# A change to a kernel

A Trainium2 kernel in raw Bass. Each change is traced through the code before it is run; then its result is given, and at the end why.

## The kernel

This version passes the check below. Parts that the changes do not touch are left out, as marked.

~~~python
import concourse.bass as bass
from concourse import mybir
from contextlib import ExitStack
P = 128
EPS = 1e-05
HALF_RANGE = 2048
ALU = mybir.AluOpType
ACT = mybir.ActivationFunctionType
AX = mybir.AxisListType
F32 = mybir.dt.float32
F16 = mybir.dt.float16
I32 = mybir.dt.int32
# ... lines 13 to 17 left out
def offsets(table):
    at, out = 0, {}
# ... lines 20 to 23 left out
def gated_blocks_kernel(nc, A, out):
    B, N, D = A["x"].shape
    NC, DC = 32, 96
    K = N // P
    T = B * K
    J = B * NC
    X = 8
    H1, HD = 8, 64
    C1 = H1 * HD // P
    F1 = 512
    M1 = F1 // P
    TS = T + X - 1
    S = TS * P
# ... lines 37 to 40 left out
    SC0, SC1 = float(D) ** -0.5, float(HD) ** -0.5
    assert S <= HALF_RANGE
    with ExitStack() as ctx:
        def sb(name, shape, dt=F32):
            return ctx.enter_context(nc.sbuf_tensor(name, shape, dt))
        bank = [ctx.enter_context(nc.psum_tensor(f"bank{i}", [P, 512], F32)) for i in range(8)]
# ... lines 47 to 50 left out
        def E(name, rows=P):
            a, b = eo[name]
            return early[0:rows, a:b]
        def Lt(name, rows=P):
            a, b = lo_[name]
# ... lines 56 to 62 stand in the diff
        st = sb("stats", [P, T, 6])
        mv = sb("mean_var", [P, T, 2])
        va = sb("var_eps", [P, T])
# ... lines 66 to 74 stand in the diff
        cva = sb("ctx_var_eps", [J, 1])
        crs = sb("ctx_rstd", [J, 1])
        c2T = sb("ctx_normT", [DC, J])
# ... lines 78 to 99 stand in the diff
        pr = sb("probs", [P, 2, 512])
        pTh = sb("probsT_hi", [P, 2, 512], F16)
        pTl = sb("probsT_lo", [P, 2, 512], F16)
        mx = sb("row_max", [P, 2, 16])
        sm = sb("row_sum", [P, 2, 16])
        ri = sb("row_inv", [P, 2, 16])
        w0 = sb("w0", [P, 2, X * P])
        w0h = sb("w0_hi", [P, 2, X * P], F16)
        w0l = sb("w0_lo", [P, 2, X * P], F16)
        w1 = sb("w1", [P, 2, X * F1])
        w1h = sb("w1_hi", [P, 2, X * F1], F16)
        w1l = sb("w1_lo", [P, 2, X * F1], F16)
# ... lines 112 to 118 left out
        yg = sb("expert_out", [P, 2, 512])
        lg = sb("logits", [P, T, X])
# ... lines 121 to 126 left out
        gt = sb("expert_gate", [P, T, X])
        zs = sb("denom", [P, T])
# ... lines 129 to 136 left out
        base = sb("base", [P, X])
# ... lines 138 to 145 left out
        iotas = sb("slot_row", [P, S], F16)
        slotc = sb("slot_col", [P, TS])
        zh = sb("z_hi", [P, T, D], F16)
# ... lines 149 to 153 left out
        made = {}
        def s(name):
            if name not in made:
                made[name] = ctx.enter_context(nc.semaphore(name))
            return made[name]
# ... lines 159 to 161 left out
        def half(t, b):
            return t[:, b * K:(b + 1) * K]
# ... lines 164 to 170 stand in the diff
        def on_pool(g, k):
            return k in ((), (), (1, 3, 5, 7), (1, 3, 5, 6, 7), range(T))[g]
# ... lines 173 to 177 left out
        def gather_onehot(eng, g, k):
            a, b = slots(g)
            return eng.tensor_scalar(G[:, k, a:b], iotas[:, a:b], pos[:, k:k + 1], None, ALU.is_equal)
# ... lines 181 to 186 stand in the diff
            sp.dma_start(half(x, 0), tok(A["x"], 0)).then_inc(s("x_in0"), 16)
            sp.dma_start(early[:, eo["wk0"][0]:], A["early"][:, eo["wk0"][0]:]).then_inc(s("weights0_in"), 16)
            sp.dma_start(half(x, 1), tok(A["x"], 1)).then_inc(s("x_in1"), 16)
            sp.dma_start(w0[:, :, :], A["w0"]).then_inc(s("w0_in"), 16)
            sp.dma_start(lay1[:, :, :], A["attn1"]).then_inc(s("attn1_in"), 16)
            sp.dma_start(late[:, :], A["late"]).then_inc(s("late_in"), 16)
            for i in range(2):
                sp.dma_start(w1[:, i, :], A["w1"][:, i, :]).then_inc(s(f"w1_in{i}"), 16)
            sp.dma_start(b12f[:, :], A["b12"]).then_inc(s("b12_in"), 16)
            for b in range(B):
                sp.wait_ge(s("x4"), b + 1)
                sp.dma_start(tok(out, b), half(x, b)).then_inc(s("stored"), 16)
            sp.wait_ge(s("stored"), 16 * B)
# ... lines 200 to 252 stand in the diff
            pool.wait_ge(s("pos"), 1)
            pool.wait_ge(s("w1_lo"), W1S)
# ... lines 255 to 259 left out
        def _(act):
            a = nc.scalar
            act.wait_ge(s("early_in"), 16)
            a.activation(tg[:, :], E("gates"), ACT.Tanh).then_inc(s("tanh"), 1)
# ... lines 264 to 322 stand in the diff
                act.wait_ge(s("gather_ps"), g + 1)
                if g >= 2:
                    act.wait_ge(s("h1_ps"), GROUPS[g - 2][1])
                a.copy(zsh[:, g % 2, 0:b0 - a0], bank[4 + g % 2][:, 0:b0 - a0]).then_inc(s("sorted_hi"), 1)
            sorted_hi(0)
            sorted_hi(1)
            for b in range(B):
                act.wait_ge(s("pos_ps"), b + 1)
                a.copy(posr[:, b * N:(b + 1) * N], bank[b][:, :]).then_inc(s("pos_row"), 1)
            def y1_hi(t):
# ... lines 333 to 335 left out
                a.copy(yhl[:, t % 2, 0, :], y1b[t % 2][:, 0:D]).then_inc(s("y1_hi"), 1)
# ... lines 337 to 347 left out
        def _(pe):
            mm, tr = nc.tensor.matmul, nc.tensor.transpose
            def mm3(out_ap, sh, sl, mh, ml, start=True, stop=True):
                mm(out_ap, sh, mh, start=start, stop=False, skip_group_check=True)
                mm(out_ap, sh, ml, start=False, stop=False, skip_group_check=True)
                return mm(out_ap, sl, mh, start=False, stop=stop, skip_group_check=True)
            pe.wait_ge(s("early_in"), 16)
            pe.wait_ge(s("cz"), 1)
            tr(bank[6][0:DC, 0:J], cz[:, :], ident[0:J, 0:J]).then_inc(s("ctx_tr"), 1)
# ... lines 357 to 359 left out
            mm(bank[7][:, J:2 * J], E("wv0", DC), c2T[:, :], start=True, stop=True).then_inc(s("kv0_ps"), 1)
            def transpose_z(i, b):
                pe.wait_ge(s("z"), i * B + b + 1)
# ... lines 363 to 388 stand in the diff
            for c in range(C1):
                last = mm(bank[4][:, 256 + c * J:256 + (c + 1) * J], lay1[0:DC, 2, c * P:(c + 1) * P], E("ctxT", DC), start=True, stop=True)
            last.then_inc(s("kv1_ps"), 1)
# ... lines 392 to 398 stand in the diff
            pe.wait_ge(s("kv1"), 1)
            for c in range(C1):
                last = mm(bank[5][:, c * P:(c + 1) * P], lay1[:, 0, c * P:(c + 1) * P], kb1[:, c], start=True, stop=True)
            last.then_inc(s("kq1_ps"), 1)
            for b in range(B):
# ... lines 404 to 487 stand in the diff
            for k in range(T):
                n = T - k
# ... lines 490 to 517 left out
            def up1(t):
# ... lines 519 to 524 left out
                for c in range(M1):
                    at = bass.ds(e * F1 + c * P, P)
# ... lines 527 to 531 left out
            def down1(t, e):
# ... lines 533 to 535 left out
                for c in range(M1):
                    at = bass.ds(e * F1 + c * P, P)
# ... lines 538 to 564 left out
        def _(dve):
            v = nc.vector
            step = [0]
            def link(ins):
                step[0] += 1
                ins.then_inc(s("dve_step"), 1)
                dve.wait_ge(s("dve_step"), step[0])
            def stats(i, b):
                for k in range(K):
                    last = v.bn_stats(st[:, b * K + k, :], x[:, b * K + k, :])
                link(last)
                for k in range(K):
                    last = v.bn_aggr(mv[:, b * K + k, :], st[:, b * K + k, :])
                link(last)
                if i == 0:
                    v.tensor_scalar(half(va, b), mv[:, b * K:(b + 1) * K, 1], 1.0 + EPS, EPS * EPS, ALU.mult, ALU.add).then_inc(s("var"), 1)
                else:
                    v.tensor_scalar(half(va, b), mv[:, b * K:(b + 1) * K, 1], EPS, None, ALU.add).then_inc(s("var"), 1)
            def apply(i, b):
                dve.wait_ge(s("rstd"), i * B + b + 1)
                for k in range(K):
                    t = b * K + k
                    last = v.tensor_scalar(z[:, t, :], x[:, t, :], mv[:, t, 0:1], rs[:, t:t + 1], ALU.subtract, ALU.mult)
                last.then_inc(s("z"), 1)
            def zT_lo(i, b):
                dve.wait_ge(s("zT_hi"), i * B + b + 1)
                v.tensor_tensor(zTl[:, b, :], bank[b][:, :], zTh[:, b, :], ALU.subtract).then_inc(s("zT_lo"), 1)
            def split(hi, lo, src):
                link(v.tensor_copy(hi, src))
                return v.tensor_tensor(lo, src, hi, ALU.subtract)
# ... lines 595 to 597 left out
            v.tensor_scalar(cva[:, :], cmv[:, 1:2], EPS, None, ALU.add).then_inc(s("cvar"), 1)
            dve.wait_ge(s("crstd"), 1)
            v.tensor_scalar(cz[:, :], E("ctx", J), cmv[:, 0:1], crs[:, 0:1], ALU.subtract, ALU.mult).then_inc(s("cz"), 1)
            dve.wait_ge(s("x_in0"), 16)
            stats(0, 0)
# ... lines 603 to 683 stand in the diff
                    link(v.tensor_tensor(half(lg, b), ps, Lt("b_gate").unsqueeze(1).to_broadcast(full), ALU.add))
                for k in range(K):
                    last = v.max(m8[:, b * K + k, :], lg[:, b * K + k, :])
                link(last)
                shift = lambda: v.tensor_tensor(half(ls, b), half(lg, b), bc(m8[:, b * K:(b + 1) * K, 0], full), ALU.subtract).then_inc(s("lshift"), 1)
                if i == 0:
                    shift()
                for k in range(K):
                    last = v.max_index(i8[:, b * K + k, :], m8[:, b * K + k, :], lg[:, b * K + k, :])
                link(last)
                which = Lt("iota8").unsqueeze(1).to_broadcast(full)
                if i == 1:
                    v.tensor_tensor(half(oh16, b), which, bc(i8[:, b * K:(b + 1) * K, 0], full), ALU.is_equal).then_inc(s("chosen"), 1)
                    shift()
                last = v.tensor_tensor(half(oh, b), which, bc(i8[:, b * K:(b + 1) * K, 0], full), ALU.is_equal)
                if i == 0:
                    link(v.tensor_tensor(half(oh2, b), which, bc(i8[:, b * K:(b + 1) * K, 1], full), ALU.is_equal))
                    link(v.tensor_tensor(half(oh, b), half(oh, b), half(oh2, b), ALU.add))
            def gate_values(i, b):
                full = [P, K, X]
                dve.wait_ge(s("lexp"), i * B + b + 1)
                link(v.tensor_reduce(half(zs, b), half(ex, b), AX.X, ALU.add))
                link(v.reciprocal(half(zs, b), half(zs, b)))
# ... lines 707 to 713 stand in the diff
                dve.wait_ge(s("h_hi"), u + 1)
                v.scalar_tensor_tensor(hl[:, u % 2, :], bank[2 + u % 2][:, :], 0.0, hh[:, u % 2, :], ALU.max, ALU.subtract).then_inc(s("h_lo"), 1)
# ... lines 716 to 745 stand in the diff
                if u == X + 3:
# ... lines 747 to 787 stand in the diff
            rank = bank[7][:, 128:128 + (T + 1) * X].rearrange("p (t e) -> p t e", e=X)
            link(v.tensor_tensor(cmp[:, :, :], bc(rank[:, T, :], [P, X, 8]), Lt("thresholds").rearrange("p (e j) -> p e j", e=X), ALU.is_gt))
# ... lines 790 to 794 left out
            v.tensor_reduce(pos[:, :], pt8[:, :, :], AX.X, ALU.add).then_inc(s("pos"), 1)
            dve.wait_ge(s("pos"), 1)
            dve.wait_ge(s("iotas"), 1)
# ... lines 798 to 801 left out
            dve.wait_ge(s("w1_lo"), W1S)
# ... lines 803 to 813 left out
            def sorted_lo(g):
                a0, b0 = slots(g)
                dve.wait_ge(s("sorted_hi"), g + 1)
                v.tensor_tensor(zsl[:, g % 2, 0:b0 - a0], bank[4 + g % 2][:, 0:b0 - a0], zsh[:, g % 2, 0:b0 - a0], ALU.subtract).then_inc(s("sorted_lo"), 1)
# ... lines 818 to 849 left out
def kernel(**inputs):
# ... lines 851 to 855 left out
    X, M = 8, 4
    def table(columns, parts):
        at, width = offsets(columns)
        out = np.zeros((P, width), np.float32)
        for name, part in parts.items():
            lo, hi = at[name]
# ... lines 862 to 864 left out
    def rows(v, n=P):
        return np.broadcast_to(v.reshape(1, -1), (n, v.size))
# ... lines 867 to 872 left out
    sent = {
        "x": a["x"],
        "early": table(EARLY, {
            "ident": np.eye(P, dtype=np.float32), "ctx": ctx, "ctxT": ctx.T,
# ... lines 877 to 883 stand in the diff
            "before": p[:, None] < p[None, :], "iota8": rows(np.arange(X)),
            "before8": rows(P * (np.arange(X)[None, :] < np.arange(X)[:, None])),
# ... lines 886 to 911 left out
~~~

## The check

Each version is built for the chip and then run in the instruction-level simulator with its race detector on. The run must end, and the outputs must be finite and agree with the reference within bounds. A version can fail by a data race, a semaphore race, a deadlock, NaN or inf, wrong values, a read of memory that it has not written, or a refusal by the build. The simulator fills memory that was never written with NaN and refuses most reads of bytes that still belong to an earlier tile.

## Change 1, to the kernel above

~~~diff
--- before.py
+++ after.py
@@ -56,7 +56,6 @@
             return late[0:rows, a:b]
         ident = E("ident")
         x = sb("x_res", [P, T, D])
-        xb = sb("x_plus_bias", [P, T, D])
         z = sb("z", [P, T, D])
         zTh = sb("zT_hi", [P, B, N], F16)
         zTl = sb("zT_lo", [P, B, N], F16)
@@ -66,9 +65,9 @@
         rs = sb("rstd", [P, T])
         nhalf = sb("minus_half", [P, T])
         mask4g = sb("mask4g", [P, 4])
-        onesf = sb("ones_row", [1, P], F16)
+        ones_row = sb("ones_row", [1, P], F16)
+        ones_row32 = sb("ones_row32", [1, P])
         tg = sb("tanh_gates", [P, 4])
-        bog = sb("bias_gated", [P, 2, D])
         cz = sb("ctx_norm", [J, DC])
         cst = sb("ctx_stats", [J, 6])
         cmv = sb("ctx_mean_var", [J, 2])
@@ -78,22 +77,17 @@
         kT0 = sb("kT0", [P, J])
         vT0 = sb("vT0", [P, B, 4, NC])
         kq0 = sb("kq0", [D, J])
-        kq0g = sb("kq0g", [D, J])
         kq0h = sb("kq0_hi", [D, J], F16)
         kq0l = sb("kq0_lo", [D, J], F16)
-        c0f = sb("score_bias", [1, J])
         c0h = sb("score_bias_hi", [1, B, 4, NC], F16)
         c0l = sb("score_bias_lo", [1, B, 4, NC], F16)
-        vo0 = sb("vo0", [P, B, 4, D])
         vo0h = sb("vo0_hi", [P, B, 4, D], F16)
         vo0l = sb("vo0_lo", [P, B, 4, D], F16)
         lay1 = sb("attn1_weights", [P, 4, 512])
         kb1 = sb("k_blocks", [P, C1, 2, J])
         vb1 = sb("v_blocks", [P, C1, B, 2, NC])
-        kq1 = sb("kq1", [D, B, H1 * NC])
         kq1h = sb("kq1_hi", [D, B, H1 * NC], F16)
         kq1l = sb("kq1_lo", [D, B, H1 * NC], F16)
-        vo1 = sb("vo1", [P, B, 2, D])
         vo1h = sb("vo1_hi", [P, B, 2, D], F16)
         vo1l = sb("vo1_lo", [P, B, 2, D], F16)
         sd = sb("scores_shifted", [P, 2, 512])
@@ -164,7 +158,7 @@
         def bc(a, shape):
             return a.unsqueeze(len(a.shape)).to_broadcast(shape)
         UW = X * P // 2
-        W1S = 8
+        W1S = 16
         w0f, w0hf, w0lf = (t[:, :, :].rearrange("p a n -> p (a n)") for t in (w0, w0h, w0l))
         w1f, w1hf, w1lf = (t[:, :, :].rearrange("p a n -> p (a n)") for t in (w1, w1h, w1l))
         W1W = 2 * X * F1 // W1S
@@ -181,6 +175,17 @@
         def onehots_made(pool_side, g, k):
             return sum(on_pool(i, j) == pool_side for i in range(g + 1) for j in range(T) if (i, j) <= (g, k))
         h1b, y1b = (bank[2], bank[6]), (bank[3], bank[7])
+        W1EARLY = 6
+        def gated_on_act(u):
+            return u >= X - 1 or u % 2 == 1
+        def gated_count(u):
+            return sum(gated_on_act(i) == gated_on_act(u) for i in range(u + 1))
+        score_bank = (bank[6], bank[6], bank[3], bank[2])
+        probs_bank = (bank[7], bank[7], bank[4], bank[5])
+        out_bank = (bank[0], bank[2], bank[6], bank[7])
+        logit_bank = {(1, 0): bank[6], (1, 1): bank[7], (3, 0): bank[3], (3, 1): bank[2]}
+        def out1_ps(q):
+            return out_bank[q][:, 0:2 * D]
         @block.sync
         def _(sp):
             sp.dma_start(early[:, 0:eo["wk0"][0]], A["early"][:, 0:eo["wk0"][0]]).then_inc(s("early_in"), 16)
@@ -200,53 +205,54 @@
         @block.gpsimd
         def _(pool):
             pool.memset(nhalf[:, :], -0.5).then_inc(s("nhalf"), 1)
-            pool.memset(onesf[:, :], 1.0)
+            pool.memset(ones_row[:, :], 1.0)
+            pool.memset(ones_row32[:, :], 1.0)
             pool.memset(ones16[:, :], 1.0).then_inc(s("ones"), 1)
             pool.wait_ge(s("nhalf"), 1)
             pool.wait_ge(s("cvar"), 1)
             pool.tensor_tensor(crs[:, :], cva[:, :], nhalf[0:J, 0:1], ALU.pow).then_inc(s("crstd"), 1)
+            def slot_numbers(i):
+                w = S // 4
+                return pool.iota(iotas[:, i * w:(i + 1) * w], [[1, w]], base=i * w, channel_multiplier=0, allow_small_or_imprecise_dtypes=True)
             def rstd(i, b):
                 pool.wait_ge(s("var"), i * B + b + 1)
                 pool.tensor_tensor(half(rs, b), half(va, b), half(nhalf, b), ALU.pow).then_inc(s("rstd"), 1)
-            def add_bias(i, b):
-                if i == 0:
-                    pool.wait_ge(s("bias_gated"), 1)
-                pool.tensor_tensor(half(xb, b), half(x, b), bog[:, i].unsqueeze(1).to_broadcast([P, K, D]), ALU.add).then_inc(s("xb"), 1)
             def low_part(dst, src, hi, a, n):
                 return pool.tensor_tensor(dst[:, a:a + n], src[:, a:a + n], hi[:, a:a + n], ALU.subtract)
+            def w1_lo(i):
+                pool.wait_ge(s("w1_hi"), i + 1)
+                low_part(w1lf, w1f, w1hf, i * W1W, W1W).then_inc(s("w1_lo"), 1)
+            slot_numbers(0)
             rstd(0, 0)
+            slot_numbers(1)
+            slot_numbers(2)
             rstd(0, 1)
-            add_bias(0, 0)
-            add_bias(0, 1)
+            slot_numbers(3)
+            pool.iota(slotc[:, :], [[P, TS]], base=0, channel_multiplier=1, allow_small_or_imprecise_dtypes=True).then_inc(s("iotas"), 1)
             for i in range(4):
                 pool.wait_ge(s("w0_hi"), i + 1)
                 low_part(w0lf, w0f, w0hf, i * UW, UW).then_inc(s("w0_lo"), 1)
-            pool.iota(iotas[:, :], [[1, S]], base=0, channel_multiplier=0, allow_small_or_imprecise_dtypes=True)
-            pool.iota(slotc[:, :], [[P, TS]], base=0, channel_multiplier=1, allow_small_or_imprecise_dtypes=True).then_inc(s("iotas"), 1)
             rstd(1, 0)
             rstd(1, 1)
+            for i in range(W1EARLY):
+                w1_lo(i)
             def collect(u):
                 b = u // X
-                pool.wait_ge(s("y_gated"), u + 1)
+                pool.wait_ge(s("y_gated_act" if gated_on_act(u) else "y_gated_dve"), gated_count(u))
                 if u:
                     pool.wait_ge(s("x2"), u)
                 pool.tensor_tensor(half(x, b), half(x, b), yg[:, u % 2, :].rearrange("p (k d) -> p k d", k=K), ALU.add).then_inc(s("x2"), 1)
-            for u in range(X):
-                collect(u)
-            for u in range(X, 2 * X):
+            for u in range(2 * X):
                 collect(u)
                 if u == X + 2:
                     rstd(2, 0)
-                    add_bias(1, 0)
+            w1_lo(W1EARLY)
             rstd(2, 1)
-            add_bias(1, 1)
-            for i in range(W1S):
-                pool.wait_ge(s("w1_hi"), i + 1)
-                low_part(w1lf, w1f, w1hf, i * W1W, W1W).then_inc(s("w1_lo"), 1)
-                if i == 3:
+            for i in range(W1EARLY + 1, W1S):
+                w1_lo(i)
+                if i == W1EARLY + 3:
                     rstd(3, 0)
-                if i == 5:
-                    rstd(3, 1)
+            rstd(3, 1)
             for b in range(B):
                 pool.wait_ge(s("z_hi"), b + 1)
                 pool.tensor_tensor(half(zl, b), half(z, b), half(zh, b), ALU.subtract).then_inc(s("z_lo"), 1)
@@ -264,59 +270,123 @@
             def zT_hi(i, b):
                 act.wait_ge(s("zT_ps"), i * B + b + 1)
                 a.copy(zTh[:, b, :], bank[b][:, :]).then_inc(s("zT_hi"), 1)
-            zT_hi(0, 0)
-            zT_hi(0, 1)
-            act.wait_ge(s("w0_in"), 16)
-            for i in range(4):
+            def hi(dst, src, **kw):
+                return a.activation(dst, src, ACT.Copy, **kw)
+            def w0_hi(i):
+                if i == 0:
+                    act.wait_ge(s("w0_in"), 16)
                 a.copy(w0hf[:, i * UW:(i + 1) * UW], w0f[:, i * UW:(i + 1) * UW]).then_inc(s("w0_hi"), 1)
-                if i < 2:
-                    act.wait_ge(s("shift0"), i + 1)
-                    a.activation(pr[:, i, 0:P], sd[:, i, 0:P], ACT.Exp, scale=SC0).then_inc(s("exp0"), 1)
-            for b in range(B):
+            def w1_hi(i):
+                if i % (W1S // 2) == 0:
+                    act.wait_ge(s(f"w1_in{i // (W1S // 2)}"), 16)
+                a.copy(w1hf[:, i * W1W:(i + 1) * W1W], w1f[:, i * W1W:(i + 1) * W1W]).then_inc(s("w1_hi"), 1)
+            def exp0(b):
+                act.wait_ge(s("shift0"), b + 1)
+                a.activation(pr[:, b, 0:P], sd[:, b, 0:P], ACT.Exp, scale=SC0).then_inc(s("exp0"), 1)
+            def probs0_hi(b):
                 act.wait_ge(s("pT0_ps"), b + 1)
                 a.copy(pTh[:, b, 0:P], bank[2 + b][:, P:2 * P]).then_inc(s("pT0_hi"), 1)
-            zT_hi(1, 0)
             def lexp(i, b):
                 act.wait_ge(s("lshift"), i * B + b + 1)
                 a.activation(half(ex, b), half(ls, b), ACT.Exp).then_inc(s("lexp"), 1)
+            zT_hi(0, 0)
+            act.wait_ge(s("kq0_ps"), 1)
+            a.copy(kq0[:, :], bank[5][:, 0:J]).then_inc(s("kq0"), 1)
+            act.wait_ge(s("c0_ps"), 1)
+            a.copy(c0h[:, :, :, :], bank[7][0:1, 256:256 + J].rearrange("p (b j) -> p b j", b=B).unsqueeze(2).to_broadcast([1, B, 4, NC])).then_inc(s("c0_hi"), 1)
+            act.wait_ge(s("mask_gated"), 1)
+            act.wait_ge(s("vo0_ps"), 1)
+            for k in range(K):
+                last = a.activation(vo0h[:, :, k, :], bank[6][:, 0:B * D].rearrange("p (b d) -> p b d", b=B), ACT.Copy, scale=mask4g[:, k:k + 1])
+            last.then_inc(s("vo0_hi"), 1)
+            zT_hi(0, 1)
+            w0_hi(0)
+            exp0(0)
+            w0_hi(1)
+            exp0(1)
+            w0_hi(2)
+            probs0_hi(0)
+            w0_hi(3)
+            probs0_hi(1)
+            act.wait_ge(s("kv1_ps"), 1)
+            for hd in range(2):
+                a.activation(kb1[:, :, hd, :], bank[4][:, 0:256].rearrange("p (c j) -> p c j", c=C1), ACT.Copy, scale=E("mask2")[:, hd:hd + 1])
+            for hd in range(2):
+                last = a.activation(vb1[:, :, :, hd, :], bank[4][:, 256:512].rearrange("p (c b j) -> p c b j", c=C1, b=B), ACT.Copy, scale=E("mask2")[:, hd:hd + 1])
+            last.then_inc(s("kv1"), 1)
+            w1_hi(0)
+            act.wait_ge(s("kq1_ps"), 1)
+            a.copy(kq1h[:, :, :].rearrange("p b (h j) -> p h b j", h=H1), bank[5][:, :].rearrange("p (h b j) -> p h b j", h=H1, b=B)).then_inc(s("kq1_hi"), 1)
+            act.wait_ge(s("vo1_ps"), 1)
+            a.activation(vo1h[:, :, :, :].rearrange("p b g d -> p (b g d)"), bank[4][:, :], ACT.Copy, scale=tg[:, 1:2]).then_inc(s("vo1_hi"), 1)
+            w1_hi(1)
+            zT_hi(1, 0)
+            w1_hi(2)
+            w1_hi(3)
+            w1_hi(4)
+            w1_hi(5)
             lexp(0, 0)
             def hidden0(u):
                 act.wait_ge(s("h_ps"), u + 1)
                 if u >= 2:
                     act.wait_ge(s("y_ps"), u - 1)
                 a.activation(hh[:, u % 2, :], bank[2 + u % 2][:, :], ACT.Relu).then_inc(s("h_hi"), 1)
-            done = [0]
-            def w1_hi():
-                i = done[0]
-                done[0] += 1
-                if i % 4 == 0:
-                    act.wait_ge(s(f"w1_in{i // 4}"), 16)
-                a.copy(w1hf[:, i * W1W:(i + 1) * W1W], w1f[:, i * W1W:(i + 1) * W1W]).then_inc(s("w1_hi"), 1)
-            for u in range(2 * X):
-                hidden0(u)
-                if u == 1:
-                    zT_hi(1, 1)
-                if u == 3:
-                    lexp(0, 1)
-                if u in (4, 6, 8, 14):
-                    w1_hi()
-                if u == X + 4:
-                    zT_hi(2, 0)
-            for q in range(T // 2):
+            def gated(u):
+                e, b = u % X, u // X
+                act.wait_ge(s("y_ps"), u + 1)
+                if u >= 2:
+                    act.wait_ge(s("x2"), u - 1)
+                act.wait_ge(s("gates_made"), b + 1)
+                for k in range(K):
+                    last = a.activation(yg[:, u % 2, k * D:(k + 1) * D], bank[4 + u % 2][:, k * D:(k + 1) * D], ACT.Copy, scale=gt[:, b * K + k, e:e + 1])
+                last.then_inc(s("y_gated_act"), 1)
+            def exp1(q):
                 act.wait_ge(s("shift1"), q + 1)
                 a.activation(pr[:, q % 2, :], sd[:, q % 2, :], ACT.Exp, scale=SC1).then_inc(s("exp1"), 1)
-                if q == 0:
-                    zT_hi(2, 1)
-                w1_hi()
+            def probs1_hi(q):
                 act.wait_ge(s("pT1_ps"), q + 1)
                 if q >= 2:
                     act.wait_ge(s("o1_ps"), q - 1)
-                a.copy(pTh[:, q % 2, :], bank[4 + q % 2][:, :]).then_inc(s("pT1_hi"), 1)
-            for b in range(B):
-                zT_hi(3, b)
-            for b in range(B):
+                a.copy(pTh[:, q % 2, :], probs_bank[q][:, :]).then_inc(s("pT1_hi"), 1)
+            def z_hi(b):
                 a.copy(half(zh, b), half(z, b)).then_inc(s("z_hi"), 1)
+            hidden0(0)
+            for u in range(2 * X):
+                if u + 1 < 2 * X:
+                    hidden0(u + 1)
+                if gated_on_act(u):
+                    gated(u)
+                if u == 2:
+                    zT_hi(1, 1)
+                if u == 5:
+                    lexp(0, 1)
+                if u in (3, 4):
+                    w1_hi(3 + u)
+                if u == X + 4:
+                    zT_hi(2, 0)
+                if u == X + 6:
+                    exp1(0)
+            w1_hi(8)
+            probs1_hi(0)
+            exp1(1)
+            w1_hi(9)
+            w1_hi(10)
+            w1_hi(11)
+            zT_hi(2, 1)
+            probs1_hi(1)
+            w1_hi(12)
+            w1_hi(13)
+            exp1(2)
+            w1_hi(14)
+            probs1_hi(2)
+            exp1(3)
+            zT_hi(3, 0)
+            w1_hi(15)
+            probs1_hi(3)
+            z_hi(0)
             lexp(1, 0)
+            zT_hi(3, 1)
+            z_hi(1)
             lexp(1, 1)
             def sorted_hi(g):
                 a0, b0 = slots(g)
@@ -363,26 +433,30 @@
                 for k in range(K):
                     last = tr(bank[b][:, k * P:(k + 1) * P], z[:, b * K + k, :], ident[:, :])
                 last.then_inc(s("zT_ps"), 1)
+            def scores0(b):
+                pe.wait_ge(s("zT_lo"), b + 1)
+                pe.wait_ge(s("kq0_lo"), 1)
+                for k in range(K):
+                    mm3(bank[2 + b][:, k * NC:(k + 1) * NC], zTh[:, b, k * P:(k + 1) * P], zTl[:, b, k * P:(k + 1) * P],
+                        kq0h[:, b * NC:(b + 1) * NC], kq0l[:, b * NC:(b + 1) * NC], start=k == 0, stop=False)
+                pe.wait_ge(s("c0_lo"), 1)
+                mm(bank[2 + b][:, 0:P], ones_row[:, :], c0h[0:1, b], start=False, stop=False, skip_group_check=True)
+                mm(bank[2 + b][:, 0:P], ones_row[:, :], c0l[0:1, b], start=False, stop=True, skip_group_check=True).then_inc(s("s0_ps"), 1)
             transpose_z(0, 0)
             pe.wait_ge(s("kv0"), 1)
             mm(bank[5][:, 0:J], E("wq0T"), kT0[:, :], start=True, stop=True).then_inc(s("kq0_ps"), 1)
+            pe.wait_ge(s("ones"), 1)
             for b in range(B):
-                last = mm(bank[6][:, b * D:(b + 1) * D], vT0[:, b], E("wo0"), start=True, stop=True)
+                mm(bank[6][:, b * D:(b + 1) * D], vT0[:, b], E("wo0"), start=True, stop=False, skip_group_check=True)
+                last = mm(bank[6][:, b * D:(b + 1) * D], ones_row32[:, :], E("bo0", 1), start=False, stop=True, skip_group_check=True)
             last.then_inc(s("vo0_ps"), 1)
-            transpose_z(0, 1)
             pe.wait_ge(s("kq0"), 1)
             vec = E("vecs")
             mm(bank[7][0:1, 256:256 + J], vec[:, 1:2], kq0[:, :], start=True, stop=False)
             mm(bank[7][0:1, 256:256 + J], vec[:, 2:3], kT0[:, :], start=False, stop=True).then_inc(s("c0_ps"), 1)
-            pe.wait_ge(s("c0"), 1)
-            for b in range(B):
-                pe.wait_ge(s("zT_lo"), b + 1)
-                mm(bank[2 + b][:, 0:P], onesf[:, :], c0h[0:1, b], start=True, stop=True, skip_group_check=True)
-                mm(bank[2 + b][:, 0:P], onesf[:, :], c0l[0:1, b], start=False, stop=True, skip_group_check=True)
-                for k in range(K):
-                    last = mm3(bank[2 + b][:, k * NC:(k + 1) * NC], zTh[:, b, k * P:(k + 1) * P], zTl[:, b, k * P:(k + 1) * P],
-                               kq0h[:, b * NC:(b + 1) * NC], kq0l[:, b * NC:(b + 1) * NC], start=False)
-                last.then_inc(s("s0_ps"), 1)
+            scores0(0)
+            transpose_z(0, 1)
+            scores0(1)
             pe.wait_ge(s("attn1_in"), 16)
             for c in range(C1):
                 mm(bank[4][:, c * J:(c + 1) * J], lay1[0:DC, 1, c * P:(c + 1) * P], E("ctxT", DC), start=True, stop=True)
@@ -392,7 +466,7 @@
             for b in range(B):
                 pe.wait_ge(s("p0"), b + 1)
                 tr(bank[2 + b][:, P:2 * P], pr[:, b, 0:P], ident[:, :]).then_inc(s("pT0_ps"), 1)
-            pe.wait_ge(s("vo0"), 1)
+            pe.wait_ge(s("vo0_lo"), 1)
             for b in range(B):
                 pe.wait_ge(s("pT0_lo"), b + 1)
                 mm3(bank[b][:, :], pTh[:, b, 0:P], pTl[:, b, 0:P], vo0h[:, b], vo0l[:, b]).then_inc(s("o0_ps"), 1)
@@ -404,84 +478,97 @@
                 for c in range(C1):
                     r = 64 * (c % 2)
                     at = (b * 2 + c // 2) * D
-                    last = mm(bank[4][r:r + 64, at:at + D], vb1[:, c, b], lay1[:, 3, c * P:(c + 1) * P], start=True, stop=True)
+                    last = mm(bank[4][r:r + 64, at:at + D], vb1[:, c, b], lay1[:, 3, c * P:(c + 1) * P], start=True, stop=c > 0, skip_group_check=True)
+                    if c == 0:
+                        mm(bank[4][0:NC, at:at + D], ones_row32[:, 0:NC], E("bo1", 1), start=False, stop=True, skip_group_check=True)
             last.then_inc(s("vo1_ps"), 1)
             def logits(i, b):
                 pe.wait_ge(s("zT_lo"), i * B + b + 1)
                 pe.wait_ge(s("router"), 1)
                 for k in range(K):
                     at = (b * K + k) * X
-                    last = mm3(bank[6 + b][:, at:at + X], zTh[:, b, k * P:(k + 1) * P], zTl[:, b, k * P:(k + 1) * P],
+                    last = mm3(logit_bank[i, b][:, at:at + X], zTh[:, b, k * P:(k + 1) * P], zTl[:, b, k * P:(k + 1) * P],
                                rth[:, i // 2 * X:(i // 2 + 1) * X], rtl[:, i // 2 * X:(i // 2 + 1) * X])
                 last.then_inc(s("lg_ps"), 1)
             transpose_z(1, 0)
-            pe.wait_ge(s("vo1"), 1)
             logits(1, 0)
             pe.wait_ge(s("w0_lo"), 4)
+            pe.wait_ge(s("kq1_lo"), 1)
+            pe.wait_ge(s("vo1_lo"), 1)
             def up0(u):
                 e, b = u % X, u // X
                 if u >= 2:
                     pe.wait_ge(s("h_lo"), u - 1)
                 mm3(bank[2 + u % 2][:, :], w0h[:, 0, e * P:(e + 1) * P], w0l[:, 0, e * P:(e + 1) * P], zTh[:, b, :], zTl[:, b, :]).then_inc(s("h_ps"), 1)
+            def y_taken(u):
+                pe.wait_ge(s("y_gated_act" if gated_on_act(u) else "y_gated_dve"), gated_count(u))
             def down0(u):
                 e, b = u % X, u // X
                 pe.wait_ge(s("h_lo"), u + 1)
                 if u >= 2:
-                    pe.wait_ge(s("y_gated"), u - 1)
+                    y_taken(u - 2)
                 for k in range(K):
                     last = mm3(bank[4 + u % 2][:, k * D:(k + 1) * D], hh[:, u % 2, k * P:(k + 1) * P], hl[:, u % 2, k * P:(k + 1) * P],
                                w0h[:, 1, e * P:(e + 1) * P], w0l[:, 1, e * P:(e + 1) * P])
                 last.then_inc(s("y_ps"), 1)
+            def scores1(q):
+                b = q // 2
+                if q == 1:
+                    pe.wait_ge(s("shift1"), 1)
+                if q == 3:
+                    pe.wait_ge(s("x3"), 2)
+                pe.wait_ge(s("zT_lo"), 2 * B + b + 1)
+                for v in range(2):
+                    k = (q % 2) * 2 + v
+                    last = mm3(score_bank[q][:, v * 256:(v + 1) * 256], zTh[:, b, k * P:(k + 1) * P], zTl[:, b, k * P:(k + 1) * P], kq1h[:, b], kq1l[:, b])
+                last.then_inc(s("s1_ps"), 1)
+            def turn1(q):
+                pe.wait_ge(s("p1"), q + 1)
+                if q == 1:
+                    pe.wait_ge(s("pT1_lo"), 1)
+                for v in range(4):
+                    last = tr(probs_bank[q][:, v * P:(v + 1) * P], pr[:, q % 2, v * P:(v + 1) * P], ident[:, :])
+                last.then_inc(s("pT1_ps"), 1)
+            def mix1(q):
+                b = q // 2
+                pe.wait_ge(s("pT1_lo"), q + 1)
+                for v in range(2):
+                    for g in range(2):
+                        c = (v * 2 + g) * P
+                        last = mm3(out1_ps(q)[:, v * D:(v + 1) * D], pTh[:, q % 2, c:c + P], pTl[:, q % 2, c:c + P],
+                                   vo1h[:, b, g, :], vo1l[:, b, g, :], start=g == 0, stop=g == 1)
+                last.then_inc(s("o1_ps"), 1)
             up0(0)
             for u in range(2 * X):
                 if u + 1 < 2 * X:
                     up0(u + 1)
+                if u == X + 6:
+                    scores1(0)
                 down0(u)
-                if u == 0:
+                if u == 2:
                     transpose_z(1, 1)
-                if u == 1:
+                if u == 4:
                     logits(1, 1)
-                if u == X + 3:
+                if u == X + 4:
                     transpose_z(2, 0)
-            def scores1(q):
-                b = q // 2
-                if q >= 2:
-                    pe.wait_ge(s("shift1"), q - 1)
-                pe.wait_ge(s("zT_lo"), 2 * B + b + 1)
-                for v in range(2):
-                    k = (q % 2) * 2 + v
-                    last = mm3(bank[2 + q % 2][:, v * 256:(v + 1) * 256], zTh[:, b, k * P:(k + 1) * P], zTl[:, b, k * P:(k + 1) * P], kq1h[:, b], kq1l[:, b])
-                last.then_inc(s("s1_ps"), 1)
-            def turn1(q):
-                pe.wait_ge(s("p1"), q + 1)
-                for v in range(4):
-                    last = tr(bank[4 + q % 2][:, v * P:(v + 1) * P], pr[:, q % 2, v * P:(v + 1) * P], ident[:, :])
-                last.then_inc(s("pT1_ps"), 1)
-            def mix1(q):
-                b = q // 2
-                pe.wait_ge(s("pT1_lo"), q + 1)
-                if q >= 2:
-                    pe.wait_ge(s("x3"), q - 1)
-                for v in range(2):
-                    for g in range(2):
-                        c = (v * 2 + g) * P
-                        last = mm3(bank[6 + q % 2][:, v * D:(v + 1) * D], pTh[:, q % 2, c:c + P], pTl[:, q % 2, c:c + P],
-                                   vo1h[:, b, g, :], vo1l[:, b, g, :], start=g == 0, stop=g == 1)
-                last.then_inc(s("o1_ps"), 1)
-            pe.wait_ge(s("y_gated"), 2 * X)
-            scores1(0)
             scores1(1)
             turn1(0)
+            mix1(0)
+            y_taken(2 * X - 2)
+            y_taken(2 * X - 1)
             transpose_z(2, 1)
-            for q in range(T // 2):
-                if q + 2 < T // 2:
-                    scores1(q + 2)
-                if q + 1 < T // 2:
-                    turn1(q + 1)
-                mix1(q)
-            for b in range(B):
-                transpose_z(3, b)
-                logits(3, b)
+            turn1(1)
+            scores1(2)
+            mix1(1)
+            scores1(3)
+            turn1(2)
+            transpose_z(3, 0)
+            mix1(2)
+            logits(3, 0)
+            turn1(3)
+            mix1(3)
+            transpose_z(3, 1)
+            logits(3, 1)
             rank = bank[7][:, 128:128 + (T + 1) * X]
             pe.wait_ge(s("chosen"), B)
             mm(rank[:, 0:T * X], before16[:, :], oh16[:, :, :], start=True, stop=True, skip_group_check=True)
@@ -603,81 +690,74 @@
             vec = E("vecs")
             dve.wait_ge(s("ctx_tr"), 1)
             v.tensor_scalar(c2T[:, :], bank[6][0:DC, 0:J], vec[0:DC, 5:6], vec[0:DC, 6:7], ALU.mult, ALU.add).then_inc(s("ctx_T"), 1)
+            dve.wait_ge(s("tanh"), 1)
+            v.tensor_scalar(mask4g[:, :], E("mask4"), tg[:, 0:1], None, ALU.mult).then_inc(s("mask_gated"), 1)
             apply(0, 0)
-            dve.wait_ge(s("x_in1"), 16)
-            stats(0, 1)
             dve.wait_ge(s("kv0_ps"), 1)
             v.tensor_scalar(kT0[:, :], bank[7][:, 0:J], vec[:, 3:4], None, ALU.add)
             v.tensor_scalar(vT0[:, :, :, :], bank[7][:, J:2 * J].rearrange("p (b j) -> p b j", b=B).unsqueeze(2).to_broadcast([P, B, 4, NC]),
                             vec[:, 4:5], None, ALU.add).then_inc(s("kv0"), 1)
+            dve.wait_ge(s("x_in1"), 16)
+            stats(0, 1)
+            dve.wait_ge(s("kq0_ps"), 1)
+            dve.wait_ge(s("kq0"), 1)
+            link(v.tensor_scalar(kq0h[:, :], bank[5][:, 0:J], vec[:, 0:1], None, ALU.mult))
+            v.scalar_tensor_tensor(kq0l[:, :], bank[5][:, 0:J], vec[:, 0:1], kq0h[:, :], ALU.mult, ALU.subtract).then_inc(s("kq0_lo"), 1)
+            zT_lo(0, 0)
+            dve.wait_ge(s("c0_hi"), 1)
+            v.tensor_tensor(c0l[:, :, :, :], bank[7][0:1, 256:256 + J].rearrange("p (b j) -> p b j", b=B).unsqueeze(2).to_broadcast([1, B, 4, NC]),
+                            c0h[:, :, :, :], ALU.subtract).then_inc(s("c0_lo"), 1)
             apply(0, 1)
-            dve.wait_ge(s("kq0_ps"), 1)
-            v.tensor_copy(kq0[:, :], bank[5][:, 0:J]).then_inc(s("kq0"), 1)
-            link(v.tensor_scalar(kq0g[:, :], bank[5][:, 0:J], vec[:, 0:1], None, ALU.mult))
-            link(split(kq0h[:, :], kq0l[:, :], kq0g[:, :]))
-            dve.wait_ge(s("tanh"), 1)
-            link(v.tensor_scalar(mask4g[:, :], E("mask4"), tg[:, 0:1], None, ALU.mult))
-            dve.wait_ge(s("c0_ps"), 1)
-            link(v.tensor_copy(c0f[:, :], bank[7][0:1, 256:256 + J]))
-            c0b = c0f[:, :].rearrange("p (b j) -> p b j", b=B).unsqueeze(2).to_broadcast([1, B, 4, NC])
-            split(c0h[:, :, :, :], c0l[:, :, :, :], c0b).then_inc(s("c0"), 1)
-            for b in range(B):
-                zT_lo(0, b)
-            dve.wait_ge(s("vo0_ps"), 1)
-            for b in range(B):
-                v.tensor_tensor(vo0[:, b], bank[6][:, b * D:(b + 1) * D].unsqueeze(1).to_broadcast([P, 4, D]),
-                                bc(mask4g[:, :], [P, 4, D]), ALU.mult)
-            for i in range(2):
-                last = v.tensor_scalar(bog[:, i], E(f"bo{i}"), tg[:, i:i + 1], None, ALU.mult)
-            last.then_inc(s("bias_gated"), 1)
-            def softmax(Sc, q, Gr, w, shift, expd, done, count, between=None):
-                sq, pq = (t[:, q, 0:Gr * w].rearrange("p (g w) -> p g w", g=Gr) for t in (sd, pr))
-                m, u, r = mx[:, q, 0:Gr], sm[:, q, 0:Gr], ri[:, q, 0:Gr]
-                link(v.tensor_reduce(m, Sc, AX.X, ALU.max))
-                v.tensor_tensor(sq, Sc, bc(m, [P, Gr, w]), ALU.subtract).then_inc(s(shift), 1)
-                if between:
-                    between()
+            def softmax_shift(Sc, q, Gr, w, shift):
+                sq = sd[:, q, 0:Gr * w].rearrange("p (g w) -> p g w", g=Gr)
+                link(v.tensor_reduce(mx[:, q, 0:Gr], Sc, AX.X, ALU.max))
+                v.tensor_tensor(sq, Sc, bc(mx[:, q, 0:Gr], [P, Gr, w]), ALU.subtract).then_inc(s(shift), 1)
+            def softmax_divide(q, Gr, w, expd, made, count):
+                pq = pr[:, q, 0:Gr * w].rearrange("p (g w) -> p g w", g=Gr)
                 dve.wait_ge(s(expd), count)
-                link(v.tensor_reduce(u, pq, AX.X, ALU.add))
-                link(v.reciprocal(r, u))
-                v.tensor_tensor(pq, pq, bc(r, [P, Gr, w]), ALU.mult).then_inc(s(done), 1)
-            def split_vo0(b):
-                split(vo0h[:, b], vo0l[:, b], vo0[:, b]).then_inc(s("vo0"), 1)
-            for b in range(B):
+                link(v.tensor_reduce(sm[:, q, 0:Gr], pq, AX.X, ALU.add))
+                link(v.reciprocal(ri[:, q, 0:Gr], sm[:, q, 0:Gr]))
+                v.tensor_tensor(pq, pq, bc(ri[:, q, 0:Gr], [P, Gr, w]), ALU.mult).then_inc(s(made), 1)
+            def shift0(b):
                 dve.wait_ge(s("s0_ps"), b + 1)
-                softmax(bank[2 + b][:, 0:P].rearrange("p (k j) -> p k j", k=K), b, K, NC, "shift0", "exp0", "p0", b + 1,
-                        lambda: link(split(vo0h[:, b], vo0l[:, b], vo0[:, b])))
-            v.tensor_copy(mask4g[:, 0:1], mask4g[:, 0:1]).then_inc(s("vo0"), 1)
-            dve.wait_ge(s("kv1_ps"), 1)
-            for hd in range(2):
-                v.tensor_scalar(kb1[:, :, hd, :], bank[4][:, 0:256].rearrange("p (c j) -> p c j", c=C1), E("mask2")[:, hd:hd + 1], None, ALU.mult)
-            for hd in range(2):
-                last = v.tensor_scalar(vb1[:, :, :, hd, :], bank[4][:, 256:512].rearrange("p (c b j) -> p c b j", c=C1, b=B), E("mask2")[:, hd:hd + 1], None, ALU.mult)
-            last.then_inc(s("kv1"), 1)
-            for b in range(B):
+                softmax_shift(bank[2 + b][:, 0:P].rearrange("p (k j) -> p k j", k=K), b, K, NC, "shift0")
+            def probs0_lo(b):
                 dve.wait_ge(s("pT0_hi"), b + 1)
                 v.tensor_tensor(pTl[:, b, 0:P], bank[2 + b][:, P:2 * P], pTh[:, b, 0:P], ALU.subtract).then_inc(s("pT0_lo"), 1)
             def first_out(b):
                 dve.wait_ge(s("o0_ps"), b + 1)
-                dve.wait_ge(s("xb"), b + 1)
-                link(v.tensor_tensor(half(x, b), bank[b][:, :].rearrange("p (k d) -> p k d", k=K), half(xb, b), ALU.add))
-                stats(1, b)
+                link(v.tensor_tensor(half(x, b), bank[b][:, :].rearrange("p (k d) -> p k d", k=K), half(x, b), ALU.add))
+            shift0(0)
+            dve.wait_ge(s("vo0_hi"), 1)
+            for k in range(K):
+                last = v.scalar_tensor_tensor(vo0l[:, :, k, :], bank[6][:, 0:B * D].rearrange("p (b d) -> p b d", b=B), mask4g[:, k:k + 1],
+                                              vo0h[:, :, k, :], ALU.mult, ALU.subtract)
+            last.then_inc(s("vo0_lo"), 1)
+            softmax_divide(0, K, NC, "exp0", "p0", 1)
+            zT_lo(0, 1)
+            shift0(1)
+            probs0_lo(0)
+            softmax_divide(1, K, NC, "exp0", "p0", 2)
             first_out(0)
+            stats(1, 0)
+            probs0_lo(1)
             dve.wait_ge(s("late_in"), 16)
             split(rth[:, :], rtl[:, :], late[:, 0:2 * X]).then_inc(s("router"), 1)
+            apply(1, 0)
             first_out(1)
-            apply(1, 0)
-            dve.wait_ge(s("kq1_ps"), 1)
-            for b in range(B):
-                v.tensor_copy(kq1[:, b].rearrange("p (h j) -> p h j", h=H1), bank[5][:, :].rearrange("p (h b j) -> p h b j", h=H1, b=B)[:, :, b, :])
-            dve.wait_ge(s("vo1_ps"), 1)
-            v.tensor_scalar(vo1[:, :, :, :].rearrange("p b g d -> p (b g d)"), bank[4][:, :], tg[:, 1:2], None, ALU.mult).then_inc(s("vo1"), 1)
+            stats(1, 1)
             zT_lo(1, 0)
+            dve.wait_ge(s("kq1_hi"), 1)
+            v.tensor_tensor(kq1l[:, :, :].rearrange("p b (h j) -> p h b j", h=H1), bank[5][:, :].rearrange("p (h b j) -> p h b j", h=H1, b=B),
+                            kq1h[:, :, :].rearrange("p b (h j) -> p h b j", h=H1), ALU.subtract).then_inc(s("kq1_lo"), 1)
+            dve.wait_ge(s("vo1_hi"), 1)
+            v.scalar_tensor_tensor(vo1l[:, :, :, :].rearrange("p b g d -> p (b g d)"), bank[4][:, :], tg[:, 1:2],
+                                   vo1h[:, :, :, :].rearrange("p b g d -> p (b g d)"), ALU.mult, ALU.subtract).then_inc(s("vo1_lo"), 1)
             apply(1, 1)
             def gate(i, b, kind):
                 full = [P, K, X]
                 dve.wait_ge(s("lg_ps"), i * B + b + 1)
-                ps = bank[6 + b][:, b * K * X:(b + 1) * K * X].rearrange("p (t e) -> p t e", t=K)
+                ps = logit_bank[2 * i + 1, b][:, b * K * X:(b + 1) * K * X].rearrange("p (t e) -> p t e", t=K)
                 if i == 0:
                     link(v.tensor_copy(half(lg, b), ps))
                 else:
@@ -707,7 +787,7 @@
                 link(v.tensor_scalar(half(zs, b), half(zs, b), tg[:, 2 + i:3 + i], None, ALU.mult))
                 if i == 0:
                     link(v.tensor_tensor(half(gt, b), half(ex, b), half(oh, b), ALU.mult))
-                    link(v.tensor_tensor(half(gt, b), half(gt, b), bc(half(zs, b), full), ALU.mult))
+                    v.tensor_tensor(half(gt, b), half(gt, b), bc(half(zs, b), full), ALU.mult).then_inc(s("gates_made"), 1)
             gate(0, 0, 0)
             gate_values(0, 0)
             def lo0(u):
@@ -716,30 +796,43 @@
             def gated(u):
                 e, b = u % X, u // X
                 dve.wait_ge(s("y_ps"), u + 1)
+                dve.wait_ge(s("gates_made"), b + 1)
                 if u >= 2:
                     dve.wait_ge(s("x2"), u - 1)
                 v.tensor_tensor(yg[:, u % 2, :].rearrange("p (k d) -> p k d", k=K), bank[4 + u % 2][:, :].rearrange("p (k d) -> p k d", k=K),
-                                bc(gt[:, b * K:(b + 1) * K, e], [P, K, D]), ALU.mult).then_inc(s("y_gated"), 1)
+                                bc(gt[:, b * K:(b + 1) * K, e], [P, K, D]), ALU.mult).then_inc(s("y_gated_dve"), 1)
+            def shift1(q):
+                dve.wait_ge(s("s1_ps"), q + 1)
+                if q >= 2:
+                    dve.wait_ge(s("exp1"), q - 1)
+                softmax_shift(score_bank[q][:, :].rearrange("p (g j) -> p g j", j=NC), q % 2, 16, NC, "shift1")
+            def divide1(q):
+                softmax_divide(q % 2, 16, NC, "exp1", "p1", q + 1)
+            def probs1_lo(q):
+                dve.wait_ge(s("pT1_hi"), q + 1)
+                v.tensor_tensor(pTl[:, q % 2, :], probs_bank[q][:, :], pTh[:, q % 2, :], ALU.subtract).then_inc(s("pT1_lo"), 1)
+            def out1(q):
+                dve.wait_ge(s("o1_ps"), q + 1)
+                v.tensor_tensor(x[:, 2 * q:2 * q + 2, :], out1_ps(q).rearrange("p (u d) -> p u d", u=2),
+                                x[:, 2 * q:2 * q + 2, :], ALU.add).then_inc(s("x3"), 1)
             lo0(0)
             for u in range(2 * X):
                 if u + 1 < 2 * X:
                     lo0(u + 1)
-                if u == 1:
+                if not gated_on_act(u):
+                    gated(u)
+                if u == 2:
                     zT_lo(1, 1)
-                if u == 2:
+                if u == 4:
                     gate(0, 1, 0)
+                if u == 5:
                     gate_values(0, 1)
-                if u == 4:
-                    link(split(kq1h[:, :, :], kq1l[:, :, :], kq1[:, :, :]))
-                if u == 5:
-                    link(split(vo1h[:, :, :, :], vo1l[:, :, :, :], vo1[:, :, :, :]))
                 if u == 6:
                     v.tensor_copy(before16[:, :], Lt("before"))
                     v.tensor_copy(ident16[:, :], ident)
                     dve.wait_ge(s("b12_in"), 16)
                     link(v.tensor_copy(b12s[:, :], b12f[:, :]))
                     v.tensor_tensor(b12s[32:BR, :], b12f[32:BR, :], b12s[32:BR, :], ALU.subtract)
-                gated(u)
                 if u == X + 1:
                     dve.wait_ge(s("x2"), X)
                     stats(2, 0)
@@ -747,41 +840,35 @@
                     apply(2, 0)
                 if u == X + 4:
                     zT_lo(2, 0)
+                if u == X + 6:
+                    shift1(0)
+            divide1(0)
             dve.wait_ge(s("x2"), 2 * X)
             stats(2, 1)
-            def lo1(q):
-                dve.wait_ge(s("pT1_hi"), q + 1)
-                v.tensor_tensor(pTl[:, q % 2, :], bank[4 + q % 2][:, :], pTh[:, q % 2, :], ALU.subtract).then_inc(s("pT1_lo"), 1)
-            def out1(q):
-                dve.wait_ge(s("o1_ps"), q + 1)
-                dve.wait_ge(s("xb"), B + q // 2 + 1)
-                v.tensor_tensor(x[:, 2 * q:2 * q + 2, :], bank[6 + q % 2][:, 0:2 * D].rearrange("p (u d) -> p u d", u=2),
-                                xb[:, 2 * q:2 * q + 2, :], ALU.add).then_inc(s("x3"), 1)
-            for q in range(T // 2):
-                dve.wait_ge(s("s1_ps"), q + 1)
-                if q >= 2:
-                    dve.wait_ge(s("pT1_ps"), q - 1)
-                    out1(q - 2)
-                def between():
-                    if q == 0:
-                        apply(2, 1)
-                    if q == 1:
-                        zT_lo(2, 1)
-                    if q:
-                        lo1(q - 1)
-                    if q == 3:
-                        dve.wait_ge(s("x3"), 2)
-                        stats(3, 0)
-                softmax(bank[2 + q % 2][:, :].rearrange("p (g j) -> p g j", j=NC), q % 2, 16, NC, "shift1", "exp1", "p1", q + 1, between)
-            out1(T // 2 - 2)
-            lo1(T // 2 - 1)
+            shift1(1)
+            probs1_lo(0)
+            apply(2, 1)
+            divide1(1)
+            zT_lo(2, 1)
+            out1(0)
+            probs1_lo(1)
+            shift1(2)
+            out1(1)
+            dve.wait_ge(s("x3"), 2)
+            stats(3, 0)
+            divide1(2)
+            shift1(3)
             apply(3, 0)
-            out1(T // 2 - 1)
+            probs1_lo(2)
+            divide1(3)
+            zT_lo(3, 0)
+            out1(2)
+            probs1_lo(3)
+            gate(1, 0, 1)
+            out1(3)
             dve.wait_ge(s("x3"), T // 2)
             stats(3, 1)
-            zT_lo(3, 0)
             apply(3, 1)
-            gate(1, 0, 1)
             zT_lo(3, 1)
             gate(1, 1, 1)
             dve.wait_ge(s("rank_ps"), 1)
@@ -877,7 +964,7 @@
             "gates": rows(np.concatenate([a["g_xattn"], a["g_ffn"]])), "vecs": vecs,
             "mask4": p[:, None] // 32 == np.arange(4), "mask2": p[:, None] // 64 == np.arange(2),
             "wk0": a["L0_xattn_Wk"], "wv0": a["L0_xattn_Wv"], "wq0T": a["L0_xattn_Wq"].T, "wo0": a["L0_xattn_Wo"],
-            "bo0": rows(a["L0_xattn_bo"]), "bo1": rows(a["L1_xattn_bo"]),
+            "bo0": rows(a["L0_xattn_bo"], 1), "bo1": rows(a["L1_xattn_bo"], 1),
         }),
         "late": table(LATE, {
             "routerT": a["L0_ffn_router_w"].T, "w_gate": a["L1_ffn_w_gate"], "b_gate": rows(a["L1_ffn_b_gate"]),
~~~

### Trace

1. The hunks, in order.
 - Buffers: `xb`, `bog`, `kq0g`, `c0f`, `vo0`, `kq1`, `vo1` go; `onesf` becomes `ones_row`; `ones_row32` [1,128] fp32 is new.
 - `W1S` 8 to 16, so `W1W` = 2·8·512/16 = 512. New bank tables `score_bank`, `probs_bank`, `out_bank`, `logit_bank`.
 - Pool: iota in quarters, `add_bias` removed, `w1_lo` spread out.
 - ACT: evacuates kq0, c0, vo0, kv1, kq1, vo1; takes `gated` for odd u and u >= 7.
 - PE: bias enters by ones-row matmuls; `scores0` starts with the k = 0 product; layer 1 attention is reordered.
 - DVE: residuals taken against `x`; softmax cut in two halves.
 - Host: `bo0`, `bo1` have one row.

2. Space: 2·512 for xb alone is [P,8,128] fp32 = 4 KiB released; the new row takes 512 bytes. The total falls. The EARLY widths are not printed, but `rows(...,1)` assigned into the table presumably goes to rows 0:n; lines 862-864 are left out. `E("bo0", 1)` reads row 0 only.

3. `scores0` and the accumulate bits. Is a column group starting without a cleared bit? For k = 0, `start=True` clears bank 2+b on all quadrants, output M=128. k = 1..3 use start=False: bits clear, so they overwrite, then accumulate. The two bias products cover columns 0:128, all bits set, and add. All six are finite. The later transpose to columns 128:256 of the same bank clears bits, not data; the scores have finished accumulating. This closes.

4. vo0: bank 6 [:, 0:128] with b=0 start, bias add; b=1 start clears the whole bank's bits, yet b=0 is complete. fp32 `ones_row32[:, :]` is [1,128], `E("bo0",1)` [1,D]: output [128,D], the bias on each row. The result is mask-gated, so each 32-row block has wo·v + bo. Softmax weights per block sum to one over 32 context rows; if each of the four blocks contributed bo, the bias would count four times. The layout decides: vT0 is [P,B,4,NC] broadcast over 4, and mask4 multiplies by (p//32 == k), k being the token tile, since `probs` columns are (k, j) and vo0h is [P,B,4,D]. So after the transpose the partition is (k,j); only block k feeds tile k, one head. The bias counts once, times tanh. This closes.

5. vo1: heads H1=8, groups g of 4 heads. Row block r=64(c%2), `at` from c//2. Each c covers two heads × 32. The bias is added only for c == 0, rows 0:32, so one head block per b, whose probabilities sum to one. The order within c = 0: start=True on rows 0:64 quadrants 0-1 of bank 4, stop False, then bias on rows 0:32 start=False, bits set, adds. Next c = 1 uses rows 64:128, a different quadrant; c = 2 restarts rows 0:64 at other columns, clearing bits, but the first is complete. Bank 4 previously held kv1, and ACT reads it before `kv1`, on which PE waits before kq1. kb1's own four ACT activations: increment is on the last, and ACT is strict FIFO. Closes.

6. Who writes the new ones rows before PE reads? Pool memsets `ones_row`, `ones_row32`, `ones16`, increment on the third. Same-engine completion order under one increment was in use for `onesf`, though there PE had no wait on `ones`. PE now waits `ones` >= 1 before the vo0 bias. All memsets are Pool; row 0 belongs to core 0, whose order is sequential, and the increment waits for all eight cores. Closes.

7. kq0: ACT writes kq0 from bank 5, and DVE reads bank 5 after waiting `kq0`, so ACT and DVE do not collide. Bank 7: ACT reads c0 and DVE reads it after `c0_hi`; the matmul writing c0 to row 0 cols 256:320 while DVE reads kT0 and vT0 from bank 7 0:128? PE waits `kv0` earlier, incremented after vT0. c0h is F16 with a broadcast of [1,B,4,NC]; ACT accepts 4 dims. Bank 6: vo0 matmuls after `kv0`; c2T read of bank 6 precedes on DVE. Then ACT reads bank 6, DVE after `vo0_hi`. `mask_gated` is waited by ACT. DVE's own reads of mask4g as the scalar come after waiting `vo0_hi`, which ACT issued after `mask_gated`. Closes.

8. Deadlock order at the head. ACT: zT_hi(0,0), kq0, c0, vo0, zT_hi(0,1). PE: tz(0,0), kq0, vo0, c0, scores0(0) needs `zT_lo` 1, `kq0_lo`, `c0_lo`; then tz(0,1) needs z 2. DVE gives kq0_lo, zT_lo(0,0), c0_lo, apply(0,1), shift0(0), vo0_lo, softmax_divide(0) which needs exp0 1: ACT after zT_hi(0,1), w0_hi(0). zT_hi(0,1) needs tz(0,1), after scores0(0). Fine. zT_lo(0,1), shift0(1) needs scores0(1). probs0_lo(0) needs pT0_hi(0): ACT runs exp0(1) first, needing shift0(1). PE pT0 transposes come after kv1 and kv1's wait on attn1 only. Bank 2: transpose p0(0) writes bank 2 while DVE reads bank 2? p0 comes after shift0(0). ACT's pT0_hi and DVE's lo are ordered. No cycle.

9. kv1 writes bank 4 first; ok. kq1 writes bank 5, after `kv1`: DVE's reads of bank 5 ended before kq0_lo. mix0 into bank 0, 1 waits vo0_lo and pT0_lo; earlier bank b readers are zT_lo, ordered since p0(1) on DVE follows zT_lo(0,1). x read-modify in `first_out`: in place on the same elements, DVE only. `stats(1,0)` follows a link. ACT does not read x. Pool's x2 adds begin after y_gated. DVE's stats(1,1) reads of x half 1 precede everything Pool does there, as gate depends on z.

10. logits(1,0) bank 6 after tz(1,0): readers of vo0 were waited through `vo0_lo`. Bank 4 and 5 for down0: PE waits `kq1_lo`, `vo1_lo`. up0 banks 2,3: pT0_lo waited. logits(1,1) bank 7: c0_lo waited.

11. `gated` on ACT. gated_on_act: u = 1,3,5,7,8..15, so DVE has 0,2,4,6. gated_count(2)=2; u = 7: 4; u = 15: 12. Pool `collect` waits the right counter. y_gated_act is ordered per engine. yg slot u%2: waits x2 >= u-1. ACT waits `gates_made` b+1; gate_values(0,1) at DVE u == 5; ACT u = 8. Does hidden0(u+1) in ACT before gated(u) cycle? hidden0(8) needs h_ps 9: up0(8) at u = 7 before down0(7), needs h_lo 7 and zT for b = 1.

12. up0(8) uses zTh[:,1], made by zT_hi(1,1) at ACT u == 2, needing PE tz(1,1) at u == 2. up0 does not itself wait zT_lo for b=1, but PE passed logits(1,1) with `zT_lo` 4. ACT at u = 2 needs PE down0(2), which needs h_lo 3: DVE lo0(2) at u = 1. y_taken(0): DVE gated(0). Then PE up0(4) needs h_lo 3. Fine. DVE at u = 2: lo0(3), gated(2) needs x2 >= 1, zT_lo(1,1) needs ACT. Gate at u = 4 waits lg_ps 2, PE at u = 4 after down0(4), needing h_lo 5 (lo0(4) at u = 3) and y_taken(2). DVE at u = 4: lo0(5) needs hidden0(5) at ACT u = 4, after gated(3). PE up0(5) at u=4. Fine. lexp(0,1) at ACT u = 5 after hidden0(6), gated(5); DVE gate_values at u = 5 after lo0(6), which needs hidden0(6). gated(5) needs x2 4. Closes.

13. Does zT_hi(1,1) overwrite zTh half 1 while first-layer readers remain? scores0(1) done. zT_hi(2,0) overwrites zTh[:,0] at u = 12; up0(7) read it long before; PE order puts tz(2,0) after down0(12).

14. Overlap inside the loop: scores1(0) at u = 14, after up0(15), into bank 6; readers of bank 6 are gate(0,0), finished long before `gates_made`, which PE reached through y_taken. It waits zT_lo >= 5: DVE zT_lo(2,0) at u = 12. ACT zT_hi(2,0) at u = 12 follows gated(12), whose y_ps 13 comes from down0(12). DVE at u = 12 first does lo0(13), fine. apply(2,0) around u = 11 needs rstd(2,0): Pool after collect(10), var from DVE u = 9 or so after x2 8. DVE at u == X+1 waits x2 >= 8: collect(7) needs ACT gated(7), which needs hidden0(8), done, DVE already did lo0(10) at u = 9. Closes.

15. exp1(0) on ACT at u = 14 precedes gated(15); needs shift1 1, DVE at u = 14 after lo0(15), needing hidden0(15), ACT u = 14 start. Then shift1(0) needs s1_ps. PE down0(14) needs y_taken(12), not blocked. Closes. sd and pr slot 0 were last used in layer 0.

16. After the loop: PE scores1(1) waits shift1 1, writes bank 6 after shift 0 read it. turn1(0) writes bank 7: gate(0,1) read it before gates_made. mix1(0) into bank 0: previously zT(2,0), read by zT_lo(2,0), waited. tz(2,1) into bank 1. turn1(1) bank 7 waits pT1_lo 1. scores1(2) bank 3: last h user u = 15, whose lo was waited by down0(15). mix1(1) out bank 2: h u = 14, done. scores1(3) bank 2 waits x3 2, so out1(1) read it. turn1(2) bank 4: y u = 14 taken. mix1(2) bank 6: shift1(1) read precedes p1 2. turn1(3) bank 5. mix1(3) bank 7: pT1_lo(1) waited through mix1(1).

17. tz(3,0) bank 0: readers out1(0). It waits z 7; apply(3,0) follows out1(0) on DVE. logits(3,0) bank 3: shift1(2) precedes p1 3. logits(3,1) bank 2: shift1(3) precedes p1 4. tz(3,1) bank 1: zT_lo(2,1). rank in bank 7: out1(3) before apply(3,1).

18. zTh overwrite: zT_hi(3,0) on ACT needs tz(3,0), after scores1(1) on PE. zT_hi(3,1) after scores1(3). pr slot: exp1(2) overwrites pr 0 after shift1 3; was turn1(0) finished reading? DVE `shift1(2)` follows probs1_lo(0), hence pT1_ps. exp1(3) after shift1(3) follows probs1_lo(1). sd slot: waits exp1 q-1. pTh slot 0: o1_ps. pTl slot 0: probs1_lo(2) follows pT1_hi 3, which waited o1_ps 1. Closes.

19. Post-loop order. ACT: probs1_hi(0), exp1(1), zT_hi(2,1), probs1_hi(1), exp1(2), probs1_hi(2), exp1(3), zT_hi(3,0), probs1_hi(3). DVE: divide1(0) → turn1(0); stats(2,1); shift1(1); probs1_lo(0); apply(2,1) needs rstd(2,1), Pool after w1_lo(6), hi(6) at u = 3. divide1(1); zT_lo(2,1); out1(0); probs1_lo(1); shift1(2); out1(1); stats(3,0); divide1(2); shift1(3) needs scores1(3), x3 2 given; apply(3,0) needs rstd(3,0), Pool after w1_lo(10), w1_hi 11, given before. probs1_lo(2) needs turn1(2). divide1(3) needs exp1(3), after probs1_hi(2). zT_lo(3,0) needs tz(3,0) then zT_hi. out1(2): mix1(2) after tz(3,0). probs1_lo(3): ACT after w1_hi(15); turn1(3) after logits(3,0), which needs zT_lo 7. gate(1,0,1) then uses lg. out1(3). rstd(3,1) after w1_lo(15): w1_hi(15) given. No cycle.

20. PSUM neighbours and semaphores. z_hi(0) on ACT reads z half 0: the wait is zT_hi(3,0), which followed z 7. z_hi(1) follows zT_hi(3,1). apply(3,0) writes z half 0 after tz(2,0). w1_lo final wait is W1S = 16 increments. `w1_hi` waits w1_in0 for i = 0 and w1_in1 at i = 8, covering halves of 8·512 = 4096 = X·F1. `rank` thresholds unchanged. iota quarters: S = 15·128 = 1920, w = 480; the increment is on slotc, after all four on Pool. `x3` reaches 4, and `x4` users are unprinted.

21. Does DVE read `gt` on its own without a link? `gated` waits `gates_made`. `kq0l` waits link. vT0/kT0 unchanged. ACT output dims: kq1h [p, h, b, j] is 4 dims, and the bank 5 view matches. vb1 writes [p,c,b,j], 4 dims. vo0h slice [p,b,d]. For probs-side `softmax_divide`, links are kept. ACT's `tg` scale: written by ACT's tanh and read as scale at vo1; the same-engine read has waits on `mask_gated` that DVE issued after `tanh`. Closes.

22. Forecast: banks, bits and counters all close. The riskiest new access is `scores1(1)` rewriting bank 6, closed by `pe.wait_ge(s("shift1"), 1)`. Remaining doubt lies in table rows left out and in the EARLY widths for `bo0`. A pass is forecast.

Verdict before the run: it passes the check (chance of passing: 77 in 100).

### Result

The version passed the check.

## Why change 1 passed

A near version failed with a data race:

~~~text
PsumBankConflict: PSUM bank conflict (core 0): DVE READ(bank5) and the earlier Activation READ(bank5) both use PSUM bank 5, partitions 0-31, and nothing orders them: the earlier instruction is Activation instruction #3 and engine DVE is only synchronized with Activation instructions through #1.
Prior Instruction I-214 : ACT TensorCopy wait:S[kq0_ps]>=1 out=[dt.float32@kq0_set:[[64, 128], [1, 64]]] in=[dt.float32@bank5_set:[[512, 128], [1, 64]]]  update:S[kq0]++1
[cut]
~~~

From that version to this one (the hunks that bear on the fault; 8 others are left out):

~~~diff
--- before.py
+++ after.py
@@ -695,4 +701,5 @@
             stats(0, 1)
             dve.wait_ge(s("kq0_ps"), 1)
+            dve.wait_ge(s("kq0"), 1)
             link(v.tensor_scalar(kq0h[:, :], bank[5][:, 0:J], vec[:, 0:1], None, ALU.mult))
             v.scalar_tensor_tensor(kq0l[:, :], bank[5][:, 0:J], vec[:, 0:1], kq0h[:, :], ALU.mult, ALU.subtract).then_inc(s("kq0_lo"), 1)
~~~

Bank 5 could most easily break. The change gives it two readers on different engines: `a.copy(kq0[:, :], bank[5][:, 0:J])` on ACT and, on DVE, the `kq0h` and `kq0l` instructions. Both become ready at the same increment, `kq0_ps`, so that wait alone orders each after the PE and not against the other.

The line that keeps it right is `dve.wait_ge(s("kq0"), 1)`. The ACT copy raises `kq0` on completion, so DVE starts afterwards. The near version lacks it. Its message names the pair: a DVE read of bank 5 and the earlier Activation read, instruction #3, the copy that waits `S[kq0_ps]>=1` and updates `S[kq0]`; DVE was synchronized only through #1, likely the tanh that it awaits before `mask4g`.

The deciding rule is the message's and the skill page's alike: two engines may not use one PSUM bank and quadrant at once, reads against reads included. The other evacuations that the change newly shares between ACT and DVE already carry such waits: `c0_hi`, `vo0_hi`, `kq1_hi` and `vo1_hi`. The old kernel needed none here, because DVE alone evacuated bank 5 for kq0.

On a chip. No chip run of this version is shown, and a pass in the simulator leaves that open.

The trace in hindsight. Step 7 decided it: "DVE reads bank 5 after waiting `kq0`, so ACT and DVE do not collide" rests on the line the near version lacks.

Three statements are false. Step 19 says "rstd(3,0), Pool after w1_lo(10)" and "w1_hi 11". With `W1EARLY = 6`, `i == W1EARLY + 3` is 9, so it follows w1_lo(9), which needs w1_hi count 10; the verdict is unaffected, since ACT issues that piece well before. Step 5 gives `kb1` four ACT activations, but two of the four write `vb1`. Step 20 calls the `x4` users unprinted, but the sync block's `sp.wait_ge(s("x4"), b + 1)` is printed. Neither slip touches the verdict.

Step 2 rested on the left-out table lines and "presumably". The pass settles for the simulator the doubt over `bo0` and `bo1`, and over the EARLY widths.

To carry over. When evacuation of a PSUM bank is moved so that two engines read it after the same producer, check that one reader waits on the other's completion; a wait on the producer alone does not keep two reads of one bank and quadrant apart.
